# A change to a kernel

A Trainium2 kernel in Tile. Each change is traced through the code before it is run; then its result is given, and at the end why.

## The kernel

This version passes the check below.

~~~python
from contextlib import ExitStack
import concourse.bass as bass
import concourse.tile as tile
from concourse import mybir
from concourse.masks import make_identity
from concourse._compat import with_exitstack
F32 = mybir.dt.float32
BF16 = mybir.dt.bfloat16
AF = mybir.ActivationFunctionType
ALU = mybir.AluOpType
AX = mybir.AxisListType
P = 128
EPS = 1e-5
NEG = -1e30
NEG_BF = -(2.0**100)
@with_exitstack
def kernel_body(
    ctx: ExitStack,
    tc: tile.TileContext,
    x: bass.AP,
    a_wq: bass.AP,
    a_wk: bass.AP,
    a_wv: bass.AP,
    a_wo: bass.AP,
    g1: bass.AP,
    g2: bass.AP,
    w_down: bass.AP,
    f_wq: bass.AP,
    f_wk: bass.AP,
    f_wv: bass.AP,
    w_up: bass.AP,
    router_w: bass.AP,
    w1: bass.AP,
    w2: bass.AP,
    w3: bass.AP,
    rope_a: bass.AP,
    rope_f: bass.AP,
    out: bass.AP,
):
    nc = tc.nc
    B, T, D = x.shape
    NT = T // P
    L = w_down.shape[1]
    H, HD, HP = 16, 4, 32
    NG = H // 4
    E, _, F = w1.shape
    FC = F // P
    GB = B // 2
    GT = GB * NT
    const = ctx.enter_context(tc.tile_pool(name="const", bufs=1))
    keep = ctx.enter_context(tc.tile_pool(name="keep", bufs=1))
    work = ctx.enter_context(tc.tile_pool(name="work", bufs=2))
    deep = ctx.enter_context(tc.tile_pool(name="deep", bufs=4))
    stat = ctx.enter_context(tc.tile_pool(name="stat", bufs=2))
    ps2 = ctx.enter_context(tc.tile_pool(name="ps2", bufs=3, space=bass.MemoryType.PSUM))
    ps1 = ctx.enter_context(tc.tile_pool(name="ps1", bufs=2, space=bass.MemoryType.PSUM))
    def wide(name):
        return ps2.tile([P, 2, 512], F32, tag="wide", name=name)
    def bank(name):
        return ps1.tile([P, 512], F32, tag="bank", name=name)
    x_all = keep.tile([P, B * NT, D], F32, name="x_all")
    for b in range(B):
        nc.sync.dma_start(
            out=x_all[:, b * NT : (b + 1) * NT, :],
            in_=x[b].rearrange("(t p) d -> p t d", p=P),
        )
    wqk = const.tile([P, 2, 2, D], F32, name="wqk")
    for i, w in enumerate((a_wq, a_wk)):
        nc.scalar.dma_start(out=wqk[:, i, 0, :], in_=w[0])
        nc.scalar.dma_start(out=wqk[:, i, 1, 0 : D // 2], in_=w[0][:, D // 2 : D])
        nc.scalar.dma_start(out=wqk[:, i, 1, D // 2 : D], in_=w[0][:, 0 : D // 2])
    ropea = const.tile([P, 2, T], F32, name="ropea")
    nc.scalar.dma_start(out=ropea, in_=rope_a)
    wv = const.tile([P, D], F32, name="wv")
    nc.scalar.dma_start(out=wv, in_=a_wv[0])
    wo = const.tile([P, D], F32, name="wo")
    nc.scalar.dma_start(out=wo, in_=a_wo[0])
    wdown = const.tile([P, L], F32, name="wdown")
    nc.gpsimd.dma_start(out=wdown, in_=w_down)
    wqkv = const.tile([L, 3, L], F32, name="wqkv")
    for i, w in enumerate((f_wq, f_wk, f_wv)):
        nc.gpsimd.dma_start(out=wqkv[:, i, :], in_=w)
    wup = const.tile([L, D], F32, name="wup")
    nc.gpsimd.dma_start(out=wup, in_=w_up)
    wr = const.tile([P, E], F32, name="wr")
    nc.gpsimd.dma_start(out=wr, in_=router_w)
    g1c = const.tile([P, 1], F32, name="g1c")
    nc.gpsimd.dma_start(out=g1c, in_=g1.rearrange("(p o) -> p o", o=1))
    g2c = const.tile([P, 1], F32, name="g2c")
    nc.gpsimd.dma_start(out=g2c, in_=g2.rearrange("(p o) -> p o", o=1))
    ropef = const.tile([P, NT, 2, HD], F32, name="ropef")
    nc.gpsimd.dma_start(out=ropef, in_=rope_f.rearrange("(t p) s d -> p t s d", p=P))
    w1s = const.tile([P, E, F], F32, name="w1s")
    w3s = const.tile([P, E, F], F32, name="w3s")
    w2s = const.tile([P, E, FC, D], F32, name="w2s")
    for s in range(2):
        es = slice(s * E // 2, (s + 1) * E // 2)
        nc.sync.dma_start(out=w1s[:, es, :], in_=w1[es].rearrange("e d f -> d e f"))
        nc.sync.dma_start(out=w3s[:, es, :], in_=w3[es].rearrange("e d f -> d e f"))
        nc.sync.dma_start(
            out=w2s[:, es, :, :], in_=w2[es].rearrange("e (c f) d -> f e c d", f=P)
        )
    ident = const.tile([P, P], F32, name="ident")
    make_identity(nc, ident)
    ident_bf = const.tile([P, P], BF16, name="ident_bf")
    nc.vector.tensor_copy(ident_bf, ident)
    def causal(name, dtype, fill, queries_on_partitions):
        m = const.tile([P, P], dtype, name=name)
        nc.gpsimd.memset(m, 0.0)
        sign = 1 if queries_on_partitions else -1
        nc.gpsimd.affine_select(
            out=m,
            in_=m,
            compare_op=ALU.is_ge,
            fill=fill,
            base=0,
            pattern=[[-sign, P]],
            channel_multiplier=sign,
        )
        return m
    mask_a = causal("mask_a", F32, NEG, True)
    mask_q = causal("mask_q", BF16, NEG_BF, True)
    mask_k = causal("mask_k", BF16, NEG_BF, False)
    order = const.tile([P, E], F32, name="order")
    for e in range(E):
        nc.gpsimd.memset(order[:, e : e + 1], float(E - e))
    qkpads, vpads = [], []
    for i in range(3):
        qkpad = keep.tile([P, NT, 2, 4, HP], F32, name=f"qkpad{i}")
        nc.gpsimd.memset(qkpad, 0.0)
        nc.gpsimd.memset(qkpad[:, :, 1, :, HD : HD + 1], 1.0)
        qkpads.append(qkpad)
        vpad = keep.tile([P, NT, 4, HP], F32, name=f"vpad{i}")
        nc.gpsimd.memset(vpad, 0.0)
        nc.gpsimd.memset(vpad[:, :, :, HD : HD + 1], 1.0)
        vpads.append(vpad)
    h_all = keep.tile([P, B * NT, D], F32, name="h_all")
    tT_all = keep.tile([P, B, T], F32, name="tT_all")
    gate_all = keep.tile([P, B * NT, E], F32, name="gate_all")
    def root(dst, src):
        sd = stat.tile([P, src.shape[1]], F32, tag="sd", name="sd")
        nc.scalar.activation(sd, src, AF.Sqrt)
        nc.vector.reciprocal(dst, sd)
    def ln_stats(src, n0, tag, n=GT):
        st = stat.tile([P, n, 6], F32, tag="bnst", name=f"bnst_{tag}_{n0}")
        mv = stat.tile([P, n, 2], F32, tag=f"mv_{tag}", name=f"mv_{tag}_{n0}")
        for i in range(n):
            nc.vector.bn_stats(st[:, i, :], src[:, n0 + i, :])
        for i in range(n):
            nc.vector.bn_aggr(mv[:, i, :], st[:, i, :])
        ve = stat.tile([P, n], F32, tag="ve", name=f"ve_{tag}_{n0}")
        nc.vector.tensor_scalar(ve, mv[:, :, 1], EPS, None, ALU.add)
        rstd = stat.tile([P, n], F32, tag=f"rstd_{tag}", name=f"rstd_{tag}_{n0}")
        root(rstd, ve)
        return mv, rstd
    def ln_apply(dst, src, st, i):
        mv, rstd = st
        nc.vector.tensor_scalar(
            dst, src, mv[:, i, 0:1], rstd[:, i : i + 1], ALU.subtract, ALU.mult
        )
    def rms_stats(src, n0, tag):
        ss = stat.tile([P, GT], F32, tag="ss", name=f"ss_{tag}_{n0}")
        for i in range(GT):
            sq = work.tile([P, D], F32, tag="sq", name=f"sq_{tag}_{n0}_{i}")
            nc.scalar.activation(
                sq, src[:, n0 + i, :], AF.Square, accum_out=ss[:, i : i + 1]
            )
        ve = stat.tile([P, GT], F32, tag="ve", name=f"vr_{tag}_{n0}")
        nc.vector.tensor_scalar(ve, ss, 1.0 / D, EPS, ALU.mult, ALU.add)
        rs = stat.tile([P, GT], F32, tag=f"rms_{tag}", name=f"rms_{tag}_{n0}")
        root(rs, ve)
        return rs
    def transposed(src, name, rows=P):
        ps = bank(name)
        for t in range(NT):
            nc.tensor.transpose(ps[:rows, t * P : (t + 1) * P], src[:, t, :], ident)
        return ps
    def attn_front(b, st):
        xn = work.tile([P, NT, D], F32, tag="xn", name=f"xn_{b}")
        for t in range(NT):
            ln_apply(xn[:, t, :], x_all[:, b * NT + t, :], st, (b % GB) * NT + t)
        ps = transposed(xn, f"xnT_ps_{b}")
        xnT = work.tile([P, T], F32, tag="xnT", name=f"xnT_{b}")
        nc.scalar.copy(xnT, ps)
        roped = []
        for i in range(2):
            pq = wide(f"pq_{b}_{i}")
            for s in range(2):
                nc.tensor.matmul(pq[:, s, :], wqk[:, i, s, :], xnT, start=True, stop=True)
            two = deep.tile([P, 2, T], F32, tag="pk", name=f"two_{b}_{i}", bufs=3)
            nc.vector.tensor_tensor(two, pq, ropea, ALU.mult)
            r = work.tile([P, T], F32, tag=f"roped{i}", name=f"roped_{b}_{i}")
            nc.gpsimd.tensor_tensor(r, two[:, 0, :], two[:, 1, :], ALU.add)
            roped.append(r)
        pv = bank(f"pv_{b}")
        for t in range(NT):
            nc.tensor.matmul(
                pv[:, t * P : (t + 1) * P], xnT[:, t * P : (t + 1) * P], wv, start=True, stop=True
            )
        v = work.tile([P, NT, D], F32, tag="v", name=f"v_{b}")
        nc.scalar.copy(v, pv.rearrange("p (t d) -> p t d", d=D))
        return roped[0], roped[1], v
    def attn_back(b, q, k, v):
        probs = []
        sums = work.tile([P, NT], F32, tag="sums", name=f"sums_{b}")
        for half in range(NT // 2):
            sc = wide(f"sc_{b}_{half}")
            for i in range(2):
                t = 2 * half + i
                n = (t + 1) * P
                nc.tensor.matmul(
                    sc[:, i, :n], q[:, t * P : n], k[:, :n], start=True, stop=False
                )
                nc.tensor.matmul(sc[:, i, t * P : n], ident, mask_a, start=False, stop=True)
            for i in range(2):
                t = 2 * half + i
                n = (t + 1) * P
                nmax = deep.tile([P, 1], F32, tag="nmax", name=f"nmax_{b}_{t}")
                nc.vector.tensor_reduce(nmax, sc[:, i, :n], AX.X, ALU.max, negate=True)
                p = deep.tile([P, T], F32, tag="p", name=f"p_{b}_{t}")
                nc.scalar.activation(
                    p[:, :n], sc[:, i, :n], AF.Exp, bias=nmax, accum_out=sums[:, t : t + 1]
                )
                probs.append(p)
        pT = work.tile([P, NT, T], F32, tag="pT", name=f"pT_{b}", bufs=1)
        for t in range(NT):
            ps = bank(f"pT_ps_{b}_{t}")
            for j in range(t + 1):
                nc.tensor.transpose(
                    ps[:, j * P : (j + 1) * P], probs[t][:, j * P : (j + 1) * P], ident
                )
            nc.vector.tensor_copy(
                pT[:, 0 : t + 1, t * P : (t + 1) * P],
                ps.rearrange("p (j c) -> p j c", c=P)[:, 0 : t + 1, :],
            )
        po = bank(f"po_{b}")
        for j in range(NT):
            nc.tensor.matmul(
                po[:, j * P :], v[:, j, :], pT[:, j, j * P :], start=(j == 0), stop=(j == NT - 1)
            )
        oT = work.tile([P, T], F32, tag="oT", name=f"oT_{b}")
        nc.scalar.copy(oT, po)
        rinv = work.tile([P, NT], F32, tag="rinv", name=f"rinv_{b}")
        nc.vector.reciprocal(rinv, sums)
        pr = bank(f"pr_{b}")
        for t in range(NT):
            nc.tensor.matmul(
                pr[:, t * P : (t + 1) * P], oT[:, t * P : (t + 1) * P], wo, start=True, stop=True
            )
        nc.vector.tensor_tensor(
            h_all[:, b * NT : (b + 1) * NT, :],
            pr.rearrange("p (t d) -> p t d", d=D),
            rinv.unsqueeze(2).to_broadcast([P, NT, D]),
            ALU.mult,
        )
    def between(gr):
        n0 = gr * GT
        st = ln_stats(h_all, n0, "r")
        for i in range(GT):
            ln_apply(h_all[:, n0 + i, :], h_all[:, n0 + i, :], st, i)
        for b in range(GB):
            n = slice(n0 + b * NT, n0 + (b + 1) * NT)
            nc.gpsimd.tensor_tensor(x_all[:, n, :], x_all[:, n, :], h_all[:, n, :], ALU.add)
        st = ln_stats(x_all, n0, "h")
        for i in range(GT):
            ln_apply(h_all[:, n0 + i, :], x_all[:, n0 + i, :], st, i)
        return rms_stats(h_all, n0, "h")
    def ffn_front(b, rs):
        hs = work.tile([P, NT, D], F32, tag="xn", name=f"hs_{b}")
        for t in range(NT):
            i = (b % GB) * NT + t
            nc.vector.tensor_scalar(
                hs[:, t, :], h_all[:, b * NT + t, :], rs[:, i : i + 1], None, ALU.mult
            )
        ps = transposed(hs, f"hT_ps_{b}")
        hT = work.tile([P, T], F32, tag="xnT", name=f"hT_{b}")
        nc.scalar.activation(hT, ps, AF.Copy, scale=g1c)
        pc = bank(f"pc_{b}")
        nc.tensor.matmul(pc[:L, :], wdown, hT, start=True, stop=True)
        cT = work.tile([L, T], F32, tag="cT", name=f"cT_{b}")
        nc.scalar.copy(cT, pc[:L, :])
        pw = wide(f"pqkv_{b}").rearrange("p a (c n) -> p (a c) n", c=2)
        for t in range(NT):
            nc.tensor.matmul(
                pw[:, t, : 3 * L],
                cT[:, t * P : (t + 1) * P],
                wqkv.rearrange("p a n -> p (a n)"),
                start=True,
                stop=True,
            )
        qk = pw[:, :, : 2 * L].rearrange("p t (h d) -> p t h d", d=HD)
        straight = work.tile([P, NT, 2 * H, HD], F32, tag="straight", name=f"straight_{b}")
        nc.vector.tensor_tensor(
            straight,
            qk,
            ropef[:, :, 0, :].unsqueeze(2).to_broadcast([P, NT, 2 * H, HD]),
            ALU.mult,
        )
        crossed = work.tile([P, NT, 2 * H, HD], F32, tag="crossed", name=f"crossed_{b}")
        for i in range(2):
            nc.vector.tensor_tensor(
                crossed[:, :, :, i::2],
                qk[:, :, :, 1 - i :: 2],
                ropef[:, :, 1, i::2].unsqueeze(2).to_broadcast([P, NT, 2 * H, HD // 2]),
                ALU.mult,
            )
        vs = work.tile([P, NT, H, HD], F32, tag="vs", name=f"vs_{b}")
        nc.vector.tensor_copy(
            vs, pw[:, :, 2 * L : 3 * L].rearrange("p t (h d) -> p t h d", d=HD)
        )
        o_nat = work.tile([P, NT, L], F32, tag="o_nat", name=f"o_nat_{b}")
        return straight, crossed, vs, o_nat
    def heads_front(b, g, proj):
        straight, crossed, vs, _ = proj
        turn = (b * NG + g) % 3
        qkpad, vpad = qkpads[turn], vpads[turn]
        qk = []
        for s in range(2):
            h0 = s * H + 4 * g
            nc.gpsimd.tensor_tensor(
                qkpad[:, :, s, :, 0:HD],
                straight[:, :, h0 : h0 + 4, :],
                crossed[:, :, h0 : h0 + 4, :],
                ALU.add,
            )
            ps = transposed(
                qkpad[:, :, s, :, :].rearrange("p t h d -> p t (h d)"), f"qkT_ps_{b}_{g}_{s}"
            )
            sb = deep.tile([P, T], F32, tag=f"qkT{s}", name=f"qkT_{b}_{g}_{s}", bufs=3)
            if s:
                nc.vector.tensor_copy(sb, ps)
            else:
                nc.scalar.copy(sb, ps)
            qk.append(sb)
        nc.gpsimd.tensor_copy(vpad[:, :, :, 0:HD], vs[:, :, 4 * g : 4 * g + 4, :])
        qT, kT = qk
        for t in range(NT):
            n = (t + 1) * P
            for pair in range(2):
                sc = wide(f"smax_{b}_{g}_{t}_{pair}")
                for i in range(2):
                    at = slice((2 * pair + i) * HP, (2 * pair + i) * HP + HD)
                    nc.tensor.matmul(
                        sc[:, i, :n], qT[at, t * P : n], kT[at, :n], start=True, stop=False
                    )
                for i in range(2):
                    nc.tensor.matmul(
                        sc[:, i, t * P : n], ident_bf, mask_q, start=False, stop=True
                    )
                nc.vector.tensor_reduce(
                    qkpad[:, t, 0, 2 * pair : 2 * pair + 2, HD : HD + 1],
                    sc[:, :, :n],
                    AX.X,
                    ALU.max,
                    negate=True,
                )
        return kT
    def heads_back(b, g, kT, o_nat):
        turn = (b * NG + g) % 3
        qkpad, vpad = qkpads[turn], vpads[turn]
        ps = transposed(
            qkpad[:, :, 0, :, :].rearrange("p t h d -> p t (h d)"), f"qmT_ps_{b}_{g}"
        )
        qmT = work.tile([P, T], F32, tag="qmT", name=f"qmT_{b}_{g}")
        nc.scalar.copy(qmT, ps)
        po = bank(f"po_{b}_{g}")
        steps = [(pair, j) for pair in range(2) for j in range(NT)]
        def scores(pair, j):
            n = T - j * P
            sc = wide(f"sT_{b}_{g}_{pair}_{j}")
            for i in range(2):
                at = slice((2 * pair + i) * HP, (2 * pair + i) * HP + HD + 1)
                nc.tensor.matmul(
                    sc[:, i, :n], kT[at, j * P : (j + 1) * P], qmT[at, j * P :], start=True, stop=False
                )
            for i in range(2):
                nc.tensor.matmul(sc[:, i, :P], ident_bf, mask_k, start=False, stop=True)
            p = deep.tile([P, 2, T], F32, tag="pk", name=f"pk_{b}_{g}_{pair}_{j}", bufs=3)
            nc.scalar.activation(p[:, :, :n], sc[:, :, :n], AF.Exp, scale=HD**-0.5)
            return p
        def weigh(pair, j, p):
            n = T - j * P
            for i in range(2):
                h = 2 * pair + i
                nc.tensor.matmul(
                    po[h * HP : (h + 1) * HP, j * P :],
                    vpad[:, j, h, :],
                    p[:, i, :n],
                    start=(j == 0),
                    stop=(j == NT - 1),
                )
        pending = None
        for s in steps:
            p = scores(*s)
            if pending is not None:
                weigh(*pending)
            pending = (*s, p)
        weigh(*pending)
        oT = work.tile([P, T], F32, tag="oT", name=f"foT_{b}_{g}")
        nc.vector.tensor_copy(oT, po)
        pn = bank(f"pn_{b}_{g}")
        for t in range(NT):
            nc.tensor.transpose(pn[:, t * P : (t + 1) * P], oT[:, t * P : (t + 1) * P], ident)
        pn4 = pn.rearrange("p (t h d) -> p t h d", h=4, d=HP)
        rinv = work.tile([P, NT, 4], F32, tag="frinv", name=f"frinv_{b}_{g}")
        nc.vector.reciprocal(rinv, pn4[:, :, :, HD])
        nc.vector.tensor_tensor(
            o_nat.rearrange("p t (h d) -> p t h d", d=HD)[:, :, 4 * g : 4 * g + 4, :],
            pn4[:, :, :, 0:HD],
            rinv.unsqueeze(3).to_broadcast([P, NT, 4, HD]),
            ALU.mult,
        )
    def ffn_back(b, o_nat):
        ps = transposed(o_nat, f"onT_ps_{b}", rows=L)
        onT = work.tile([L, T], F32, tag="cT", name=f"onT_{b}")
        nc.scalar.copy(onT, ps[:L, :])
        pu = bank(f"pu_{b}")
        for t in range(NT):
            nc.tensor.matmul(
                pu[:, t * P : (t + 1) * P], onT[:, t * P : (t + 1) * P], wup, start=True, stop=True
            )
        n = slice(b * NT, (b + 1) * NT)
        nc.vector.tensor_tensor(
            h_all[:, n, :], h_all[:, n, :], pu.rearrange("p (t d) -> p t d", d=D), ALU.add
        )
    def route(gr):
        n0 = gr * GT
        rs = rms_stats(h_all, n0, "t")
        logits = work.tile([P, GT, E], F32, tag="logits", name=f"logits_{gr}")
        for bb in range(GB):
            b = gr * GB + bb
            ts = work.tile([P, NT, D], F32, tag="xn", name=f"ts_{b}")
            for t in range(NT):
                i = bb * NT + t
                nc.vector.tensor_scalar(
                    ts[:, t, :], h_all[:, n0 + i, :], rs[:, i : i + 1], None, ALU.mult
                )
            ps = transposed(ts, f"tT_ps_{b}")
            nc.scalar.activation(tT_all[:, b, :], ps, AF.Copy, scale=g2c)
            pl = bank(f"pl_{b}")
            for t in range(NT):
                nc.tensor.matmul(
                    pl[:, t * E : (t + 1) * E],
                    tT_all[:, b, t * P : (t + 1) * P],
                    wr,
                    start=True,
                    stop=True,
                )
            nc.vector.tensor_copy(
                logits[:, bb * NT : (bb + 1) * NT, :],
                pl[:, : NT * E].rearrange("p (t e) -> p t e", e=E),
            )
        def tmp(tag):
            return work.tile([P, GT, E], F32, tag=tag, name=f"{tag}_{gr}")
        def one(tag):
            return work.tile([P, GT], F32, tag=tag, name=f"{tag}_{gr}")
        def spread(a):
            return a.unsqueeze(2).to_broadcast([P, GT, E])
        orders = order.unsqueeze(1).to_broadcast([P, GT, E])
        tt, red = nc.vector.tensor_tensor, nc.vector.tensor_reduce
        top = one("top")
        red(top, logits, AX.X, ALU.max)
        tt(logits, logits, spread(top), ALU.subtract)
        probs = tmp("probs")
        nc.scalar.activation(probs, logits, AF.Exp)
        total = one("total")
        red(total, probs, AX.X, ALU.add)
        rtotal = one("rtotal")
        nc.vector.reciprocal(rtotal, total)
        tt(probs, probs, spread(rtotal), ALU.mult)
        def first_of_largest(src, n):
            m = one(f"m{n}")
            red(m, src, AX.X, ALU.max)
            eq = tmp("eq")
            tt(eq, src, spread(m), ALU.is_equal)
            tt(eq, eq, orders, ALU.mult)
            f = one("f")
            red(f, eq, AX.X, ALU.max)
            oh = tmp(f"oh{n}")
            tt(oh, eq, spread(f), ALU.is_equal)
            return m, oh
        m1, oh1 = first_of_largest(probs, 1)
        rest = tmp("rest")
        nc.vector.scalar_tensor_tensor(rest, oh1, -2.0, probs, ALU.mult, ALU.add)
        m2, oh2 = first_of_largest(rest, 2)
        tt(oh1, oh1, oh2, ALU.add)
        tt(oh1, oh1, probs, ALU.mult)
        tt(m1, m1, m2, ALU.add)
        rm = one("rm")
        nc.vector.reciprocal(rm, m1)
        tt(gate_all[:, n0 : n0 + GT, :], oh1, spread(rm), ALU.mult)
    def experts(b):
        def hidden(e):
            hid = deep.tile([P, FC, T], F32, tag="pk", name=f"hid_{b}_{e}", bufs=3)
            for c in range(FC):
                ph = wide(f"ph_{b}_{e}_{c}")
                for i, w in enumerate((w1s, w3s)):
                    nc.tensor.matmul(
                        ph[:, i, :],
                        w[:, e, c * P : (c + 1) * P],
                        tT_all[:, b, :],
                        start=True,
                        stop=True,
                    )
                sil = deep.tile([P, T], F32, tag="p", name=f"sil_{b}_{e}_{c}")
                nc.scalar.activation(sil, ph[:, 0, :], AF.Silu)
                nc.vector.tensor_tensor(hid[:, c, :], sil, ph[:, 1, :], ALU.mult)
            return hid
        def collect(e, hid):
            py = bank(f"py_{b}_{e}")
            for t in range(NT):
                for c in range(FC):
                    nc.tensor.matmul(
                        py[:, t * P : (t + 1) * P],
                        hid[:, c, t * P : (t + 1) * P],
                        w2s[:, e, c, :],
                        start=(c == 0),
                        stop=(c == FC - 1),
                    )
            for t in range(NT):
                n = b * NT + t
                nc.vector.scalar_tensor_tensor(
                    h_all[:, n, :],
                    py[:, t * P : (t + 1) * P],
                    gate_all[:, n, e : e + 1],
                    h_all[:, n, :],
                    ALU.mult,
                    ALU.add,
                )
        pending = None
        for e in range(E):
            hid = hidden(e)
            if pending is not None:
                collect(*pending)
            pending = (e, hid)
        collect(*pending)
    def finish(b):
        st = ln_stats(h_all, b * NT, "o", NT)
        y = work.tile([P, NT, D], F32, tag="xn", name=f"y_{b}")
        for t in range(NT):
            ln_apply(y[:, t, :], h_all[:, b * NT + t, :], st, t)
        nc.gpsimd.tensor_tensor(y, y, x_all[:, b * NT : (b + 1) * NT, :], ALU.add)
        nc.sync.dma_start(out=out[b].rearrange("(t p) d -> p t d", p=P), in_=y)
    sts = [ln_stats(x_all, 0, "x")]
    roots = []
    front = attn_front(0, sts[0])
    sts.append(ln_stats(x_all, GT, "x"))
    for b in range(B):
        after = attn_front(b + 1, sts[(b + 1) // GB]) if b + 1 < B else None
        attn_back(b, *front)
        front = after
        if b == GB:
            roots.append(between(0))
    units = [(b, g) for b in range(B) for g in range(NG)]
    projs = {0: ffn_front(0, roots[0])}
    kT = heads_front(0, 0, projs[0])
    roots.append(between(1))
    for u, (b, g) in enumerate(units):
        ahead = None
        if u + 1 < len(units):
            b2, g2_ = units[u + 1]
            if g2_ == 0:
                projs[b2] = ffn_front(b2, roots[b2 // GB])
            ahead = heads_front(b2, g2_, projs[b2])
        heads_back(b, g, kT, projs[b][-1])
        kT = ahead
        if g == NG - 1:
            ffn_back(b, projs.pop(b)[-1])
        if (b, g) == (GB, 0):
            route(0)
    experts(0)
    route(1)
    for b in range(1, B):
        experts(b)
        finish(b - 1)
    finish(B - 1)
_INS = [
    "L0_attn_x",
    "L0_attn_wq",
    "L0_attn_wk",
    "L0_attn_wv",
    "L0_attn_wo",
    "L0_ffn_g1",
    "L0_ffn_g2",
    "L0_ffn_w_down",
    "L0_ffn_wq",
    "L0_ffn_wk",
    "L0_ffn_wv",
    "L0_ffn_w_up",
    "L0_ffn_router_w",
    "L0_ffn_w1",
    "L0_ffn_w2",
    "L0_ffn_w3",
]
_OUTS = [((8, 512, 128), "float32")]
def _tables(length, width, head):
    import numpy as np
    f = np.float32
    pos = np.arange(length, dtype=f)
    half = width // 2
    freq = np.power(f(10000.0), -np.arange(half, dtype=f) / f(half)).astype(f)
    rad = (freq[:, None] * pos[None, :]).astype(f)
    cos, sin = np.cos(rad), np.sin(rad)
    mult = f(width ** (-0.5))
    rope_a = np.stack([np.concatenate([cos, cos]), np.concatenate([-sin, sin])], axis=1) * mult
    inv = (f(1.0) / np.power(f(10000.0), np.arange(0, head, 2, dtype=f) / f(head))).astype(f)
    ang = (pos[:, None] * inv[None, :]).astype(f)
    cos, sin = np.repeat(np.cos(ang), 2, axis=1), np.repeat(np.sin(ang), 2, axis=1)
    sin[:, 0::2] *= -1
    rope_f = np.stack([cos, sin], axis=1)
    return np.ascontiguousarray(rope_a, dtype=f), np.ascontiguousarray(rope_f, dtype=f)
def kernel(**inputs):
    import numpy as _np
    import concourse.bacc as _bacc
    import concourse.tile as _tile
    from concourse import mybir as _mybir
    from concourse.bass_utils import run_bass_kernel_spmd as _run
    nc = _bacc.Bacc("TRN2", target_bir_lowering=False, num_devices=1)
    arrays, args = {}, []
    _, length, width = inputs["L0_attn_x"].shape
    rope_a, rope_f = _tables(length, width, inputs["L0_ffn_wq"].shape[0] // 16)
    given = [(name, inputs[name]) for name in _INS] + [("rope_a", rope_a), ("rope_f", rope_f)]
    for name, value in given:
        a = _np.ascontiguousarray(value)
        arrays[f"in_{name}_dram"] = a
        args.append(nc.dram_tensor(f"in_{name}_dram", a.shape, _mybir.dt.from_np(a.dtype), kind="ExternalInput").ap())
    for i, (shape, dtype) in enumerate(_OUTS):
        dt = _mybir.dt.from_np(_np.dtype(dtype))
        args.append(nc.dram_tensor(f"out_{i}_dram", shape, dt, kind="ExternalOutput").ap())
    with _tile.TileContext(nc) as tc:
        kernel_body(tc, *args)
    r = _run(nc, [arrays], core_ids=[0])
    got = tuple(r.results[0][f"out_{i}_dram"] for i in range(len(_OUTS)))
    return got[0]
~~~

## The check

Each version is built for the chip and then run in the instruction-level simulator with its race detector on. The run must end, and the outputs must be finite and agree with the reference within bounds. A version can fail by a data race, a semaphore race, a deadlock, NaN or inf, wrong values, a read of memory that it has not written, or a refusal by the build. The simulator fills memory that was never written with NaN and refuses most reads of bytes that still belong to an earlier tile. Tile gives a tile its slot at its first write; tiles of one tag take their slots in the order in which the code first writes them, while other ready work may be reordered; a deadlock over slots is found when the kernel is built. The race detector takes semaphore waits and drains, with what follows from them, as order. Queue order serves between TensorE's matmuls and transposes, except in the row-tile case below; on another engine it does not order a compute instruction's write after an earlier compute instruction's read, whatever the distance. It also counts as data races, when nothing orders them, two engines on one PSUM bank and 32-partition quadrant, reads included; two matmuls from different row tiles of one tiling mode into one bank and quadrant; and two Pool instructions in which different Q7 cores both read or both write the same 16 partitions, the cores being counted from each operand's start partition. A wait on an engine's compute instruction covers its earlier compute instructions. Most reads of SBUF or PSUM bytes last written under another tensor's name are refused, padding included.

## Change 1, to the kernel above

~~~diff
--- before.py
+++ after.py
@@ -43,6 +43,7 @@
     L = w_down.shape[1]
     H, HD, HP = 16, 4, 32
     NG = H // 4
+    HR, S9 = 64, 9 * HD
     E, _, F = w1.shape
     FC = F // P
     GB = B // 2
@@ -53,7 +54,8 @@
     deep = ctx.enter_context(tc.tile_pool(name="deep", bufs=4))
     stat = ctx.enter_context(tc.tile_pool(name="stat", bufs=2))
     ps2 = ctx.enter_context(tc.tile_pool(name="ps2", bufs=3, space=bass.MemoryType.PSUM))
-    ps1 = ctx.enter_context(tc.tile_pool(name="ps1", bufs=2, space=bass.MemoryType.PSUM))
+    ps1 = ctx.enter_context(tc.tile_pool(name="ps1", bufs=1, space=bass.MemoryType.PSUM))
+    po1 = ctx.enter_context(tc.tile_pool(name="po1", bufs=1, space=bass.MemoryType.PSUM))
     def wide(name):
         return ps2.tile([P, 2, 512], F32, tag="wide", name=name)
     def bank(name):
@@ -120,20 +122,21 @@
         return m
     mask_a = causal("mask_a", F32, NEG, True)
     mask_q = causal("mask_q", BF16, NEG_BF, True)
-    mask_k = causal("mask_k", BF16, NEG_BF, False)
     order = const.tile([P, E], F32, name="order")
     for e in range(E):
         nc.gpsimd.memset(order[:, e : e + 1], float(E - e))
-    qkpads, vpads = [], []
-    for i in range(3):
-        qkpad = keep.tile([P, NT, 2, 4, HP], F32, name=f"qkpad{i}")
-        nc.gpsimd.memset(qkpad, 0.0)
-        nc.gpsimd.memset(qkpad[:, :, 1, :, HD : HD + 1], 1.0)
-        qkpads.append(qkpad)
-        vpad = keep.tile([P, NT, 4, HP], F32, name=f"vpad{i}")
-        nc.gpsimd.memset(vpad, 0.0)
-        nc.gpsimd.memset(vpad[:, :, :, HD : HD + 1], 1.0)
-        vpads.append(vpad)
+    def ring(name, n, width, dtype, ones):
+        pads = []
+        for i in range(n):
+            pad = keep.tile([P, NT, 4, width], dtype, name=f"{name}{i}")
+            nc.gpsimd.memset(pad, 0.0)
+            if ones(i) is not None:
+                nc.gpsimd.memset(pad[:, :, :, ones(i)], 1.0)
+            pads.append(pad)
+        return pads
+    qpads = ring("qpad", 3, HR, BF16, lambda i: None)
+    kpads = ring("kpad", 2, HR, BF16, lambda i: slice(S9, S9 + 3))
+    vpads = ring("vpad", NG, HP, F32, lambda i: slice(i * 2 * HD + HD, i * 2 * HD + HD + 1))
     h_all = keep.tile([P, B * NT, D], F32, name="h_all")
     tT_all = keep.tile([P, B, T], F32, name="tT_all")
     gate_all = keep.tile([P, B * NT, E], F32, name="gate_all")
@@ -187,7 +190,7 @@
             pq = wide(f"pq_{b}_{i}")
             for s in range(2):
                 nc.tensor.matmul(pq[:, s, :], wqk[:, i, s, :], xnT, start=True, stop=True)
-            two = deep.tile([P, 2, T], F32, tag="pk", name=f"two_{b}_{i}", bufs=3)
+            two = deep.tile([P, 2, T], F32, tag="pk", name=f"two_{b}_{i}", bufs=5)
             nc.vector.tensor_tensor(two, pq, ropea, ALU.mult)
             r = work.tile([P, T], F32, tag=f"roped{i}", name=f"roped_{b}_{i}")
             nc.gpsimd.tensor_tensor(r, two[:, 0, :], two[:, 1, :], ALU.add)
@@ -265,6 +268,15 @@
         for i in range(GT):
             ln_apply(h_all[:, n0 + i, :], x_all[:, n0 + i, :], st, i)
         return rms_stats(h_all, n0, "h")
+    def split(thirds, x, shape, tag, name, bufs):
+        a, b, c = thirds
+        nc.gpsimd.tensor_copy(a, x)
+        r = work.tile(shape, F32, tag=tag, name=name, bufs=bufs)
+        nc.gpsimd.tensor_tensor(r, x, a, ALU.subtract)
+        yield
+        nc.gpsimd.tensor_copy(b, r)
+        nc.gpsimd.tensor_tensor(c, r, b, ALU.subtract)
+    made = {}
     def ffn_front(b, rs):
         hs = work.tile([P, NT, D], F32, tag="xn", name=f"hs_{b}")
         for t in range(NT):
@@ -272,13 +284,16 @@
             nc.vector.tensor_scalar(
                 hs[:, t, :], h_all[:, b * NT + t, :], rs[:, i : i + 1], None, ALU.mult
             )
+        yield
         ps = transposed(hs, f"hT_ps_{b}")
         hT = work.tile([P, T], F32, tag="xnT", name=f"hT_{b}")
         nc.scalar.activation(hT, ps, AF.Copy, scale=g1c)
+        yield
         pc = bank(f"pc_{b}")
         nc.tensor.matmul(pc[:L, :], wdown, hT, start=True, stop=True)
         cT = work.tile([L, T], F32, tag="cT", name=f"cT_{b}")
         nc.scalar.copy(cT, pc[:L, :])
+        yield
         pw = wide(f"pqkv_{b}").rearrange("p a (c n) -> p (a c) n", c=2)
         for t in range(NT):
             nc.tensor.matmul(
@@ -289,14 +304,14 @@
                 stop=True,
             )
         qk = pw[:, :, : 2 * L].rearrange("p t (h d) -> p t h d", d=HD)
-        straight = work.tile([P, NT, 2 * H, HD], F32, tag="straight", name=f"straight_{b}")
+        straight = work.tile([P, NT, 2 * H, HD], F32, tag="straight", name=f"straight_{b}", bufs=1)
         nc.vector.tensor_tensor(
             straight,
             qk,
             ropef[:, :, 0, :].unsqueeze(2).to_broadcast([P, NT, 2 * H, HD]),
             ALU.mult,
         )
-        crossed = work.tile([P, NT, 2 * H, HD], F32, tag="crossed", name=f"crossed_{b}")
+        crossed = work.tile([P, NT, 2 * H, HD], F32, tag="crossed", name=f"crossed_{b}", bufs=1)
         for i in range(2):
             nc.vector.tensor_tensor(
                 crossed[:, :, :, i::2],
@@ -305,115 +320,186 @@
                 ALU.mult,
             )
         vs = work.tile([P, NT, H, HD], F32, tag="vs", name=f"vs_{b}")
-        nc.vector.tensor_copy(
-            vs, pw[:, :, 2 * L : 3 * L].rearrange("p t (h d) -> p t h d", d=HD)
-        )
-        o_nat = work.tile([P, NT, L], F32, tag="o_nat", name=f"o_nat_{b}")
-        return straight, crossed, vs, o_nat
-    def heads_front(b, g, proj):
-        straight, crossed, vs, _ = proj
-        turn = (b * NG + g) % 3
-        qkpad, vpad = qkpads[turn], vpads[turn]
-        qk = []
-        for s in range(2):
-            h0 = s * H + 4 * g
-            nc.gpsimd.tensor_tensor(
-                qkpad[:, :, s, :, 0:HD],
-                straight[:, :, h0 : h0 + 4, :],
-                crossed[:, :, h0 : h0 + 4, :],
-                ALU.add,
-            )
-            ps = transposed(
-                qkpad[:, :, s, :, :].rearrange("p t h d -> p t (h d)"), f"qkT_ps_{b}_{g}_{s}"
-            )
-            sb = deep.tile([P, T], F32, tag=f"qkT{s}", name=f"qkT_{b}_{g}_{s}", bufs=3)
-            if s:
+        nc.scalar.copy(vs, pw[:, :, 2 * L : 3 * L].rearrange("p t (h d) -> p t h d", d=HD))
+        yield
+        rot = straight
+        nc.gpsimd.tensor_tensor(rot, straight, crossed, ALU.add)
+        yield
+        thirds = work.tile([P, NT, 2 * H, 5 * HD], BF16, tag="thirds", name=f"thirds_{b}")
+        yield from split(
+            [thirds[:, :, :, i * HD : (i + 1) * HD] for i in range(3)],
+            rot,
+            [P, NT, 2 * H, HD],
+            "crossed",
+            f"left_{b}",
+            1,
+        )
+        yield
+        nc.gpsimd.tensor_copy(
+            thirds[:, :, H : 2 * H, 3 * HD : 5 * HD], thirds[:, :, H : 2 * H, 0 : 2 * HD]
+        )
+        made[b] = thirds, vs
+    class Unit:
+        def __init__(self, n):
+            self.b, self.g = divmod(n, NG)
+            self.n = n
+            self.name = f"{self.b}_{self.g}"
+            self.p = {}
+            self.sc = {}
+        def rows(self, pad, first, step):
+            for r in range(3):
+                nc.gpsimd.tensor_copy(
+                    pad[:, :, :, r * 3 * HD : (r + 1) * 3 * HD],
+                    made[self.b][0][
+                        :, :, first + self.g : first + H : NG, r * step : r * step + 3 * HD
+                    ],
+                )
+        def queries(self):
+            self.qpad = qpads[self.n % len(qpads)]
+            self.rows(self.qpad, 0, 0)
+        def keys(self):
+            self.kpad = kpads[self.n % len(kpads)]
+            self.rows(self.kpad, H, HD)
+        def values(self):
+            nc.gpsimd.tensor_copy(
+                vpads[self.g][:, :, :, self.g * 2 * HD : self.g * 2 * HD + HD],
+                made[self.b][1][:, :, self.g :: NG, :],
+            )
+        def turned(self, pad, tag, engine, bufs):
+            ps = ps1.tile([P, 2, T], BF16, tag="bank", name=f"{tag}_{self.name}_ps")
+            for pair in range(2):
+                for t in range(NT):
+                    nc.tensor.transpose(
+                        ps[:, pair, t * P : (t + 1) * P],
+                        pad[:, t, 2 * pair : 2 * pair + 2, :].rearrange("p h r -> p (h r)"),
+                        ident_bf,
+                    )
+            sb = deep.tile([P, 2, T], BF16, tag=tag, name=f"{tag}_{self.name}", bufs=bufs)
+            if engine is nc.scalar:
+                nc.scalar.copy(sb, ps)
+            else:
                 nc.vector.tensor_copy(sb, ps)
-            else:
-                nc.scalar.copy(sb, ps)
-            qk.append(sb)
-        nc.gpsimd.tensor_copy(vpad[:, :, :, 0:HD], vs[:, :, 4 * g : 4 * g + 4, :])
-        qT, kT = qk
-        for t in range(NT):
+            return sb
+        def turn_q(self):
+            self.qT = self.turned(self.qpad, "qT", nc.vector, 2)
+            self.nm = work.tile([P, NT, 4], F32, tag="nm", name=f"nm_{self.name}")
+        def turn_k(self):
+            self.kT = self.turned(self.kpad, "kT", nc.scalar, 3)
+        def turn_m(self):
+            self.mT = self.turned(self.qpad, "mT", nc.scalar, 2)
+        def rowwise(self, t, pairs):
             n = (t + 1) * P
-            for pair in range(2):
-                sc = wide(f"smax_{b}_{g}_{t}_{pair}")
+            sc = self.sc[t, pairs] = wide(f"sm_{self.name}_{t}_{pairs[0]}")
+            for c, pair in enumerate(pairs):
                 for i in range(2):
-                    at = slice((2 * pair + i) * HP, (2 * pair + i) * HP + HD)
+                    at = slice(i * HR, i * HR + S9)
                     nc.tensor.matmul(
-                        sc[:, i, :n], qT[at, t * P : n], kT[at, :n], start=True, stop=False
+                        sc[:, i, c * n : (c + 1) * n],
+                        self.qT[at, pair, t * P : n],
+                        self.kT[at, pair, :n],
+                        start=(c == 0),
+                        stop=False,
                     )
+        def highest(self, t, pairs):
+            n, w = (t + 1) * P, len(pairs)
+            sc = self.sc.pop((t, pairs))
+            for i in range(2):
+                nc.tensor.matmul(
+                    sc[:, i, : w * n].rearrange("p (c n) -> p c n", n=n)[:, :, t * P : n],
+                    ident_bf,
+                    mask_q.unsqueeze(1).to_broadcast([P, w, P]),
+                    start=False,
+                    stop=True,
+                )
+            nc.vector.tensor_reduce(
+                self.nm[:, t, :].rearrange("p (c i) -> p i c", i=2)[:, :, pairs[0] : pairs[0] + w],
+                sc[:, :, : w * n].rearrange("p i (c n) -> p i c n", n=n),
+                AX.X,
+                ALU.max,
+                negate=True,
+            )
+        def lower(self):
+            for _ in split(
+                [self.qpad[:, :, :, S9 + i] for i in range(3)],
+                self.nm,
+                [P, NT, 4],
+                "nmr",
+                f"nmr_{self.name}",
+                2,
+            ):
+                pass
+        def columnwise(self, parts):
+            sc = self.sc[parts] = wide(f"sT_{self.name}_{parts[0][0]}_{parts[0][1]}")
+            c = 0
+            for j, pair in parts:
+                n = T - j * P
                 for i in range(2):
+                    at = slice(i * HR, i * HR + S9 + 3)
                     nc.tensor.matmul(
-                        sc[:, i, t * P : n], ident_bf, mask_q, start=False, stop=True
+                        sc[:, i, c : c + n],
+                        self.kT[at, pair, j * P : (j + 1) * P],
+                        self.mT[at, pair, j * P :],
+                        start=True,
+                        stop=True,
                     )
-                nc.vector.tensor_reduce(
-                    qkpad[:, t, 0, 2 * pair : 2 * pair + 2, HD : HD + 1],
-                    sc[:, :, :n],
-                    AX.X,
-                    ALU.max,
-                    negate=True,
-                )
-        return kT
-    def heads_back(b, g, kT, o_nat):
-        turn = (b * NG + g) % 3
-        qkpad, vpad = qkpads[turn], vpads[turn]
-        ps = transposed(
-            qkpad[:, :, 0, :, :].rearrange("p t h d -> p t (h d)"), f"qmT_ps_{b}_{g}"
-        )
-        qmT = work.tile([P, T], F32, tag="qmT", name=f"qmT_{b}_{g}")
-        nc.scalar.copy(qmT, ps)
-        po = bank(f"po_{b}_{g}")
-        steps = [(pair, j) for pair in range(2) for j in range(NT)]
-        def scores(pair, j):
-            n = T - j * P
-            sc = wide(f"sT_{b}_{g}_{pair}_{j}")
-            for i in range(2):
-                at = slice((2 * pair + i) * HP, (2 * pair + i) * HP + HD + 1)
-                nc.tensor.matmul(
-                    sc[:, i, :n], kT[at, j * P : (j + 1) * P], qmT[at, j * P :], start=True, stop=False
-                )
-            for i in range(2):
-                nc.tensor.matmul(sc[:, i, :P], ident_bf, mask_k, start=False, stop=True)
-            p = deep.tile([P, 2, T], F32, tag="pk", name=f"pk_{b}_{g}_{pair}_{j}", bufs=3)
-            nc.scalar.activation(p[:, :, :n], sc[:, :, :n], AF.Exp, scale=HD**-0.5)
-            return p
-        def weigh(pair, j, p):
-            n = T - j * P
-            for i in range(2):
-                h = 2 * pair + i
+                c += n
+        def weights(self, parts):
+            sc = self.sc.pop(parts)
+            p = deep.tile(
+                [P, 2, T], F32, tag="pk", name=f"pk_{self.name}_{parts[0][0]}_{parts[0][1]}", bufs=5
+            )
+            c, firsts = 0, []
+            for j, pair in parts:
+                self.p[j, pair] = p[:, :, c : c + T - j * P]
+                firsts.append(c)
+                c += T - j * P
+            nc.scalar.activation(p[:, :, :c], sc[:, :, :c], AF.Exp, scale=HD**-0.5)
+            for c in firsts:
+                nc.gpsimd.affine_select(
+                    out=p[:, :, c : c + P],
+                    in_=p[:, :, c : c + P],
+                    compare_op=ALU.is_ge,
+                    fill=0.0,
+                    base=0,
+                    pattern=[[0, 2], [1, P]],
+                    channel_multiplier=-1,
+                )
+        def weigh(self, j):
+            if (self.g, j) == (0, 0):
+                made[self.b] += (po1.tile([P, T], F32, tag="po", name=f"po_{self.b}"),)
+            po = made[self.b][2]
+            for h in range(4):
                 nc.tensor.matmul(
                     po[h * HP : (h + 1) * HP, j * P :],
-                    vpad[:, j, h, :],
-                    p[:, i, :n],
-                    start=(j == 0),
-                    stop=(j == NT - 1),
-                )
-        pending = None
-        for s in steps:
-            p = scores(*s)
-            if pending is not None:
-                weigh(*pending)
-            pending = (*s, p)
-        weigh(*pending)
-        oT = work.tile([P, T], F32, tag="oT", name=f"foT_{b}_{g}")
-        nc.vector.tensor_copy(oT, po)
-        pn = bank(f"pn_{b}_{g}")
+                    vpads[self.g][:, j, h, :],
+                    self.p[j, h // 2][:, h % 2, :],
+                    start=(self.g == 0 and j == 0),
+                    stop=(self.g == NG - 1 and j == 2),
+                )
+    def ffn_back(b):
+        po = made.pop(b)[2]
+        oT = work.tile([P, T], F32, tag="oT", name=f"foT_{b}")
+        nc.scalar.copy(oT, po)
+        yield
+        pn = bank(f"pn_{b}")
         for t in range(NT):
             nc.tensor.transpose(pn[:, t * P : (t + 1) * P], oT[:, t * P : (t + 1) * P], ident)
-        pn4 = pn.rearrange("p (t h d) -> p t h d", h=4, d=HP)
-        rinv = work.tile([P, NT, 4], F32, tag="frinv", name=f"frinv_{b}_{g}")
-        nc.vector.reciprocal(rinv, pn4[:, :, :, HD])
+        pn8 = pn.rearrange("p (n d) -> p n d", d=2 * HD)
+        rinv = work.tile([P, NT * H], F32, tag="frinv", name=f"frinv_{b}")
+        nc.vector.reciprocal(rinv, pn8[:, :, HD])
+        o_nat = work.tile([P, NT, L], F32, tag="o_nat", name=f"o_nat_{b}", bufs=1)
         nc.vector.tensor_tensor(
-            o_nat.rearrange("p t (h d) -> p t h d", d=HD)[:, :, 4 * g : 4 * g + 4, :],
-            pn4[:, :, :, 0:HD],
-            rinv.unsqueeze(3).to_broadcast([P, NT, 4, HD]),
+            o_nat.rearrange("p t (h d) -> p (t h) d", d=HD),
+            pn8[:, :, 0:HD],
+            rinv.unsqueeze(2).to_broadcast([P, NT * H, HD]),
             ALU.mult,
         )
-    def ffn_back(b, o_nat):
+        yield
+        yield
         ps = transposed(o_nat, f"onT_ps_{b}", rows=L)
         onT = work.tile([L, T], F32, tag="cT", name=f"onT_{b}")
         nc.scalar.copy(onT, ps[:L, :])
+        yield
         pu = bank(f"pu_{b}")
         for t in range(NT):
             nc.tensor.matmul(
@@ -426,6 +512,7 @@
     def route(gr):
         n0 = gr * GT
         rs = rms_stats(h_all, n0, "t")
+        yield
         logits = work.tile([P, GT, E], F32, tag="logits", name=f"logits_{gr}")
         for bb in range(GB):
             b = gr * GB + bb
@@ -435,8 +522,10 @@
                 nc.vector.tensor_scalar(
                     ts[:, t, :], h_all[:, n0 + i, :], rs[:, i : i + 1], None, ALU.mult
                 )
+            yield
             ps = transposed(ts, f"tT_ps_{b}")
             nc.scalar.activation(tT_all[:, b, :], ps, AF.Copy, scale=g2c)
+            yield
             pl = bank(f"pl_{b}")
             for t in range(NT):
                 nc.tensor.matmul(
@@ -450,6 +539,7 @@
                 logits[:, bb * NT : (bb + 1) * NT, :],
                 pl[:, : NT * E].rearrange("p (t e) -> p t e", e=E),
             )
+            yield
         def tmp(tag):
             return work.tile([P, GT, E], F32, tag=tag, name=f"{tag}_{gr}")
         def one(tag):
@@ -463,6 +553,7 @@
         tt(logits, logits, spread(top), ALU.subtract)
         probs = tmp("probs")
         nc.scalar.activation(probs, logits, AF.Exp)
+        yield
         total = one("total")
         red(total, probs, AX.X, ALU.add)
         rtotal = one("rtotal")
@@ -479,10 +570,13 @@
             oh = tmp(f"oh{n}")
             tt(oh, eq, spread(f), ALU.is_equal)
             return m, oh
+        yield
         m1, oh1 = first_of_largest(probs, 1)
+        yield
         rest = tmp("rest")
         nc.vector.scalar_tensor_tensor(rest, oh1, -2.0, probs, ALU.mult, ALU.add)
         m2, oh2 = first_of_largest(rest, 2)
+        yield
         tt(oh1, oh1, oh2, ALU.add)
         tt(oh1, oh1, probs, ALU.mult)
         tt(m1, m1, m2, ALU.add)
@@ -491,7 +585,7 @@
         tt(gate_all[:, n0 : n0 + GT, :], oh1, spread(rm), ALU.mult)
     def experts(b):
         def hidden(e):
-            hid = deep.tile([P, FC, T], F32, tag="pk", name=f"hid_{b}_{e}", bufs=3)
+            hid = deep.tile([P, FC, T], F32, tag="pk", name=f"hid_{b}_{e}", bufs=5)
             for c in range(FC):
                 ph = wide(f"ph_{b}_{e}_{c}")
                 for i, w in enumerate((w1s, w3s)):
@@ -551,25 +645,104 @@
         front = after
         if b == GB:
             roots.append(between(0))
-    units = [(b, g) for b in range(B) for g in range(NG)]
-    projs = {0: ffn_front(0, roots[0])}
-    kT = heads_front(0, 0, projs[0])
+    for _ in ffn_front(0, roots[0]):
+        pass
     roots.append(between(1))
-    for u, (b, g) in enumerate(units):
-        ahead = None
-        if u + 1 < len(units):
-            b2, g2_ = units[u + 1]
-            if g2_ == 0:
-                projs[b2] = ffn_front(b2, roots[b2 // GB])
-            ahead = heads_front(b2, g2_, projs[b2])
-        heads_back(b, g, kT, projs[b][-1])
-        kT = ahead
-        if g == NG - 1:
-            ffn_back(b, projs.pop(b)[-1])
-        if (b, g) == (GB, 0):
-            route(0)
+    side, later = [], []
+    def aside():
+        for tasks in (side, later):
+            while tasks:
+                try:
+                    return next(tasks[0])
+                except StopIteration:
+                    tasks.pop(0)
+    N = B * NG
+    units = [Unit(n) for n in range(N)]
+    def period(n):
+        def of(i):
+            return units[i] if 0 <= i < N else None
+        before, u, v, w = of(n - 1), of(n), of(n + 1), of(n + 2)
+        A, C, AC = (0,), (1,), (0, 1)
+        if u and u.g == 2 and u.b + 2 < B:
+            side.append(ffn_front(u.b + 2, roots[(u.b + 2) // GB]))
+        if v:
+            v.rowwise(3, A)
+            v.highest(3, A)
+        if w:
+            w.values()
+            w.queries()
+        if before:
+            before.weigh(1)
+            before.weigh(3)
+        if u:
+            u.turn_m()
+        if v:
+            v.rowwise(3, C)
+            v.highest(3, C)
+        if before:
+            before.weigh(2)
+            if before.g == NG - 1:
+                side.insert(0, ffn_back(before.b))
+                if before.b == GB - 1:
+                    later.append(route(0))
+        aside()
+        if v:
+            v.rowwise(2, A)
+        if u:
+            u.columnwise(((0, 0),))
+            u.weights(((0, 0),))
+        if v:
+            v.highest(2, A)
+        if w:
+            w.keys()
+        aside()
+        if v:
+            v.rowwise(2, C)
+        if u:
+            u.columnwise(((0, 1),))
+            u.weights(((0, 1),))
+        if v:
+            v.highest(2, C)
+        if w:
+            w.turn_q()
+        if v:
+            v.rowwise(1, AC)
+        if u:
+            u.columnwise(((1, 0), (3, 0)))
+            u.weights(((1, 0), (3, 0)))
+        if v:
+            v.highest(1, AC)
+        aside()
+        if v:
+            v.rowwise(0, AC)
+        if u:
+            u.columnwise(((1, 1), (3, 1)))
+            u.weights(((1, 1), (3, 1)))
+        if v:
+            v.highest(0, AC)
+            v.lower()
+        if w:
+            w.turn_k()
+        if u:
+            u.columnwise(((2, 0), (2, 1)))
+            u.weights(((2, 0), (2, 1)))
+            u.weigh(0)
+        aside()
+    with tc.manual_schedule():
+        side.append(ffn_front(1, roots[0]))
+        for w in units[:1]:
+            w.values()
+            w.queries()
+            w.keys()
+            w.turn_q()
+            w.turn_k()
+        for n in range(-1, N + 1):
+            period(n)
+        while side or later:
+            aside()
     experts(0)
-    route(1)
+    for _ in route(1):
+        pass
     for b in range(1, B):
         experts(b)
         finish(b - 1)
~~~

### Trace

1. The diff in order.
 - Constants `HR, S9 = 64, 36`. `ps1` goes from 2 buffers to 1, and a new PSUM pool `po1` has 1.
 - `mask_k` goes. `qkpads` become bf16 `qpads` (3) and `kpads` (2); `vpads` becomes 4 fp32 pads.
 - Tag "pk" goes to bufs=5 at all its users.
 - `split` and `made` are new. `ffn_front` becomes a generator, with `straight` and `crossed` at bufs=1 and new tiles `thirds` and `left`.
 - Class `Unit` replaces the two heads functions. `ffn_back` and `route` become generators.
 - A `period` loop runs under `tc.manual_schedule()`.

2. PSUM space. "wide" is 3 × 2 banks, "bank" 1, "po" 1: 8 of 8. `ps1.tile([P, 2, T], BF16, tag="bank")` is 2·512·2 = 2048 bytes, one bank. It fits.

3. SBUF space. Pads are 18432 bytes before (12288 + 6144) and 18432 after (6144 + 4096 + 8192). "pk" adds 8192; qT, kT, mT take 14336 against 12288; `thirds` adds 10240; removing qmT, one `straight`, one `crossed` and one `o_nat` gives back 9216; the rest is a few hundred. Growth is about 11.5 KB. E and F are not printed. With E = 8 and F = 256 the sum in 32-byte units is keep 68608, const 35072, work 63232, deep 43136, stat 2688: 212736 bytes, against about 208 KiB. That fits narrowly, but the real shapes are unseen, so a small risk stays.

4. Is the split arithmetic complete? `thirds` holds a, b, c at 0:12; for key heads 12:20 gets a, b again. `rows(qpad, 0, 0)` repeats (a,b,c) three times; `rows(kpad, H, HD)` takes 0:12, 4:16, 8:20, hence (a,b,c), (b,c,a), (c,a,b). All nine products appear once. Query heads leave 12:20 unwritten, and step 0 reads only 0:12. No unwritten byte is read.

5. Head mapping. Unit g takes heads g, g+4, g+8, g+12 in queries, keys and values. `vpads[g]` has values at columns 8g to 8g+3, ones at 8g+4, zeros elsewhere. Row h·32+8g+d of `po` is 8·(4h+g)+d, so `pn8` indexes (t, head) in natural order, with the denominator at d = 4. Correct.

6. Do partial groups lose sums? `weigh` sets start only for g=0, j=0, whose output covers all 512 columns of quadrant h. That call closes period 4b; j = 1, 3, 2 follow next period, and other g add. By the Trainium skill's PSUM page a start clears the bank only on the quadrants written, so the four h do not disturb each other. In `rowwise` with pairs (0,1) at t=1, c=0 starts the bank, and c=1 writes columns 256:512 with clear bits, so it overwrites; the mask then adds. In `columnwise` (1,0),(3,0) a second start at column 384 clears bits but no data, and nothing accumulates afterwards. Sound.

7. Row tiles. The slices are 0:36 and 64:100 (39 rows in `columnwise`), two row tiles of 64, writing sc bank 0 and bank 1. Could `pqkv`, with K = 64 in the same mode, meet a 64-based tile in bank 1? Its slot comes free only after the vector or scalar reader of the earlier tile, and that reader waited on those matmuls. The mask matmul is full height, another tiling mode. Closed.

8. Ring reuse. In period n, `w.queries` writes qpad (n+2)%3, last read by unit n−1's `turn_m` in period n−1. `w.keys` writes kpad n%2, whose unit n was turned in period n−2. `w.values` writes vpads (n+2)%4, last used by unit n−2, which finished weighing in period n−1. `turn_q` reads stale columns 36:39, but `rowwise` stops at row 36; `lower` writes them before `turn_m`. The key pad has ones in 36:39. All reads have their writer.

9. Slots in written order. qT (2): units n+1 and n+2. kT (3): n, n+1, n+2, since `columnwise` (2,·) comes after `turn_k`. mT (2) suffices. "pk" (5): five tiles per unit; `weigh(0)` frees two at the period's end, and weigh(1), weigh(3), weigh(2) free the rest before the next `weights`. "wide": at most two sc tiles live, and no `aside()` stands between a `rowwise` and its `highest`. "bank" (1): every tile is evacuated in the step that fills it. `nm` is first written a period after its tile call, two slots. No cycle.

10. The single `po`. Unit 4b+3 ends with weigh(2) early in period 4b+4; `side.insert(0, ffn_back)` then `aside()` runs its copy at once, and unit 4b+4 first writes the new `po` at that period's end. Released in time.

11. Is `made[b]` set when read? `ffn_front` needs 8 calls, with four per period. `ffn_front(1)` starts in period −1 and is needed at period 2: 12 calls. `ffn_front(b+2)` starts at period 4b+2 and is needed at 4b+6: 16 calls. `thirds` for b+2 is written at call 6, period 4b+3, after thirds b was last read in period 4b+1; `vs` likewise at 4b+2. `ffn_back` takes five calls and finishes before the next front. `route(0)` sits in `later`, behind `ffn_back(3)`; the closing `while` drains both lists. Period 32 weighs unit 31.

12. Engine legality. `split` and `affine_select` run on Pool over SBUF only; `vs` moves to ScalarE, which may read PSUM. VectorE and ScalarE share banks of `pw`, which Tile orders. bf16 transposes write bf16 in even unit-step runs. In `pn8` the product has one PSUM input.

13. Does dropping `mask_k` change values? Pattern [[0,2],[1,P]] with multiplier −1 keeps column ≥ partition, that is query ≥ key, fill 0. Exp runs before the mask, so a future key far above the row maximum could reach inf; that needs a scaled gap near 88, on four-wide heads within one diagonal block, and the zero fill removes it. Unlikely.

14. Forecast: the riskiest access is the single `po` bank across four units, closed by the copy that `side.insert(0, ...)` and the next `aside()` place before the new first write. What remains is the tight SBUF sum with unseen E and F. A pass is expected.

Verdict before the run: it passes the check (chance of passing: 80 in 100).

### Result

The version produced NaN or inf.

~~~text
NonfiniteError: dt.float32@sT_7_3_0_1_6394_set:[[1024, 128], [1, 1024]]_acted has 1 nonfinite elements, 0.000762939453125%
~~~

## Trying a fix

Step 13 named this fault: `Exp` before the causal fill. One of 128·1024 elements, the printed 0.000762939453125%, is nonfinite in `sT_7_3_0_1`: unit (7, 3), part (j=0, pair=1). A repair must mask the diagonal scores before `Exp`; `mask_q` as stationary operand gives the transposed mask.

~~~diff
--- before.py
+++ after.py
@@ -441,5 +441,8 @@
                         self.mT[at, pair, j * P :],
                         start=True,
-                        stop=True,
+                        stop=False,
+                    )
+                    nc.tensor.matmul(
+                        sc[:, i, c : c + P], mask_q, ident_bf, start=False, stop=True
                     )
                 c += n
@@ -449,20 +452,9 @@
                 [P, 2, T], F32, tag="pk", name=f"pk_{self.name}_{parts[0][0]}_{parts[0][1]}", bufs=5
             )
-            c, firsts = 0, []
+            c = 0
             for j, pair in parts:
                 self.p[j, pair] = p[:, :, c : c + T - j * P]
-                firsts.append(c)
                 c += T - j * P
             nc.scalar.activation(p[:, :, :c], sc[:, :, :c], AF.Exp, scale=HD**-0.5)
-            for c in firsts:
-                nc.gpsimd.affine_select(
-                    out=p[:, :, c : c + P],
-                    in_=p[:, :, c : c + P],
-                    compare_op=ALU.is_ge,
-                    fill=0.0,
-                    base=0,
-                    pattern=[[0, 2], [1, P]],
-                    channel_multiplier=-1,
-                )
         def weigh(self, j):
             if (self.g, j) == (0, 0):
~~~

Future keys now get -2^100 before `Exp`, which returns 0, so the later Pool fill is no longer needed. Each mask follows its own score matmul, before the next `start=True` in that bank clears the bits, so it adds. No SBUF or PSUM is added, and full-height masks already follow 64-row tiles in `highest`. The remaining risk is a fault that the early stop hid, such as the finishing outputs. Chance of passing: 90 in 100.

The patched version passed the check.

The run confirms that masking before `Exp` removes the nonfinite element and that no second fault was hidden; it does not show how a chip behaves, as the patched version was not run there. The patch cures the fault and gives up the change's Pool masking of the diagonal blocks. The restored mask and the dropped `affine_select` were not tested apart. The words "must mask" above are too strong: capping the scores before `Exp`, with the Pool fill kept, would also keep its output finite; that was not run. A separate `mask_k`, as before the change, is another way, but its 256 bytes per partition would need SBUF space freed elsewhere.

## Why change 1 failed

The rule is the check's: a version fails by "NaN or inf", and the run shows that it holds for the output of `Exp` itself, not just for what is left after the zero fill. Before the change, `nc.tensor.matmul(sc[:, i, :P], ident_bf, mask_k, start=False, stop=True)` in `scores` masked these entries ahead of the exponential.

On a chip (not run) the inf would likely be replaced by `fill=0.0` before `weigh`.

The trace in hindsight. Step 13 went wrong. It found the mechanism, "a future key far above the row maximum could reach inf", then closed it with "the zero fill removes it. Unlikely." Two things were assumed: that the scaled gap stays below 88, with no bound on the scores in the printed code, and that an inf erased later does not count. The check's text lists inf as a failure. Step 14 then dropped this risk: it named only the `po` bank and the SBUF sum.

Step 6 noted that a second start in a bank harms nothing because nothing accumulates afterwards. The patched version keeps to that: each mask is added before the next part's `start=True`, so `start=True` can stay on both parts. Masks put after both parts would need the start on the first part alone.

Step 3's total rests on assumed E and F, as the step itself says; the run got past the build.

To carry over. When a change moves a causal mask from before an exponential to after it, check whether the subtracted maximum still covers every exponentiated entry; if it covers allowed keys only, it does not bound the rest, and a later zero fill comes after any overflow.
